# A change to a kernel

A Trainium2 kernel in raw Bass. Each change is traced through the code before it is run; then its result is given, and at the end why.

## The inputs

From the reference program:

~~~python
kernel_name = 'mk_macaron_d2_jaxref_r4_19f759'
~~~

The reference program's inputs, by name, type and shape:

~~~text
L0_attn_hidden_states: float32 [2, 2048, 256]
L0_attn_Wq: float32 [256, 256]
L0_attn_bq: float32 [256]
L0_attn_Wk: float32 [256, 256]
L0_attn_bk: float32 [256]
L0_attn_Wv: float32 [256, 256]
L0_attn_bv: float32 [256]
L0_attn_W1: float32 [256, 256]
L0_attn_b1: float32 [256]
L0_attn_W2: float32 [256, 16]
L0_attn_b2: float32 [16]
L0_ffn_wg: float32 [256, 8]
L0_ffn_W: float32 [8, 256, 256]
L0_ffn_b: float32 [8, 256]
L1_attn_W_in: float32 [256, 256]
L1_attn_b_in: float32 [256]
L1_attn_W_out: float32 [256, 256]
L1_attn_b_out: float32 [256]
L1_attn_decay: float32 []
L1_attn_mix: float32 []
L1_ffn_Wg: float32 [256, 8]
L1_ffn_bg: float32 [8]
L1_ffn_W1: float32 [8, 256, 256]
L1_ffn_b1: float32 [8, 256]
L1_ffn_W2: float32 [8, 256, 256]
L1_ffn_b2: float32 [8, 256]
~~~

## The kernel

This version passes the check below. Parts that the changes do not touch are left out, as marked.

~~~python
from contextlib import ExitStack
import numpy as np
import concourse.bass as bass
from concourse import mybir
ALU = mybir.AluOpType
ACT = mybir.ActivationFunctionType
AX_X = mybir.AxisListType.X
F32 = mybir.dt.float32
BF16 = mybir.dt.bfloat16
I32 = mybir.dt.int32
P = 128
B, S = 2, 2048
D = 256
KD = D // P
T = B * S
NT = T // P
TB = S // P
E = 8
# ... lines 19 to 24 stand in the diff
LN_EPS = 1e-5
STD_EPS = 1e-6
NORM_MIN = 1e-4
PHASES = ("moe0", "attn", "moe0", "moe1", "mixer", "moe1")
# ... lines 29 to 34 stand in the diff
    def __init__(self, eng, sem):
        self.eng, self.sem, self.n, self.seen = eng, sem, 0, {}
    def wait(self, *ticks):
        for tick in ticks:
            if tick is None:
                continue
            if isinstance(tick, list):
                self.wait(*tick)
                continue
            sem, value = tick
            if self.seen.get(sem.name, 0) < value:
                self.eng.wait_ge(sem, value)
                self.seen[sem.name] = value
    def done(self, instruction):
        instruction.then_inc(self.sem, 1)
        self.n += 1
        return (self.sem, self.n)
    def last(self):
        return (self.sem, self.n) if self.n else None
class Transfers:
    def __init__(self, queue, sems):
        self.queue, self.sems, self.count, self.i = queue, sems, [0] * len(sems), 0
    def start(self, issue):
        k = self.i % len(self.sems)
        self.i += 1
        self.queue.wait((self.sems[k], self.count[k]) if self.count[k] else None)
        issue().then_inc(self.sems[k], 16)
        self.count[k] += 16
        return (self.sems[k], self.count[k])
    def all(self):
        return [(s, c) for s, c in zip(self.sems, self.count) if c]
# ... lines 66 to 68 left out
def build(nc, ctx, a, out):
    def sb(name, shape, dt=F32):
        return ctx.enter_context(nc.sbuf_tensor(name, shape, dt))
# ... lines 72 to 77 left out
    sp = Queue(nc.sync, sem("sp_done"))
    loads = Transfers(sp, [sem(f"load{i}") for i in range(12)])
    stores = Transfers(sp, [sem(f"store{i}") for i in range(8)])
    scatters = Transfers(pool, [sem(f"scatter{i}") for i in range(8)])
    gathers = Transfers(pool, [sem(f"gather{i}") for i in range(8)])
    def load(dst, src, *after):
        sp.wait(*after)
        return loads.start(lambda: nc.sync.dma_start(dst, src))
# ... lines 86 to 116 stand in the diff
    ONESF = sb("ones_f", [P, P])
    HALF = sb("half_col", [P, 1])
# ... lines 119 to 135 stand in the diff
    def take_bank(choice=range(6)):
        choice = list(choice)
        b = choice[turn[0] % len(choice)]
        turn[0] += 1
        pe.wait(bank_free[b])
# ... lines 141 to 161 stand in the diff
                                                  allow_small_or_imprecise_dtypes=True)
    io(REV[:, :], [[-1, E]], E, 0)
# ... lines 164 to 199 stand in the diff
                bn_free[t % 8] = done = dve.done(nc.vector.bn_aggr(MV[:, t, :], STATS[:, t % 8, :]))
            act.wait(done, consts)
            lo, hi = g[0], g[-1] + 1
            root = act.done(nc.scalar.activation(SD[:, lo:hi], MV[:, lo:hi, 1], ACT.Sqrt, bias=EPS[:, 0:1]))
            return lo, hi, root
        pending = statistics(groups[0])
        for i, g in enumerate(groups):
            lo, hi, root = pending
            if i + 1 < len(groups):
                pending = statistics(groups[i + 1])
            dve.wait(root)
            dve.wait(dve.done(nc.vector.reciprocal(RSTD[:, lo:hi], SD[:, lo:hi])))
            for t in g:
                yield t, dve.done(nc.vector.tensor_scalar(dest(t), X[:, t, :], MV[:, t, 0:1], RSTD[:, t:t + 1],
                                                          ALU.subtract, ALU.mult))
# ... lines 215 to 234 stand in the diff
            pair = t // 2
            b = take_bank()
            pe.wait(tick)
# ... lines 238 to 241 left out
            turned = pe.done(ins)
            act.wait(turned, st["xtr_free"][pair % 3])
            evacuated[pair] = bank_free[b] = act.done(nc.scalar.activation(
# ... lines 245 to 370 stand in the diff
        def expert_pair(j):
            e = (2 * j) // (CAP // P)
            b = take_bank()
            pe.wait(xst_ready[j], weights)
# ... lines 375 to 377 left out
                                           start=(k == 0), stop=(k == KD - 1))
            xst_free[j % ring] = pe.done(ins)
            dve.wait(pe.last(), ys_free[j % ring], weights, st["arena_free"])
# ... lines 381 to 389 stand in the diff
            if j + 2 < n_pairs:
                fetch(j + 2)
# ... lines 392 to 402 stand in the diff
            at[0] += n
            assert at[0] <= ARENA_N
            return carve(at[0] - n, n, parts)
        ring = 3
# ... lines 407 to 413 stand in the diff
        YS = part(ring * 2 * D).rearrange("p (r i d) -> p r i d", r=ring, i=2)
        w_of = lambda name, k: a[name][:, k * P:(k + 1) * P, :].rearrange("e p f -> p e f")
        weights = [load(W[:, k, :].rearrange("p (e f) -> p e f", e=E), w_of(name, k), st["arena_free"])
                   for W, name in ((W1, "w1"), (W2, "w2")) for k in range(KD)]
        BR = carve(L1 + 2 * KD * E * D + E * D, E * D, 1)
        PART = carve(L1 + 2 * KD * E * D + 2 * E * D, E * D // 2, 1).bitcast(BF16)
        for n, name in enumerate(("b1", "b2")):
            got = load(BR, a[name], st["arena_free"], dve.last() if n else None)
            dve.wait(got, st["arena_free"])
            for i in range(3):
                dve.wait(dve.done(nc.vector.tensor_copy(PART, BR)))
                placed = load(B3[n][i:i + 1, :], PART, dve.last())
                if i < 2:
                    dve.wait(dve.done(nc.vector.tensor_tensor(BR, BR, PART, ALU.subtract)))
# ... lines 428 to 453 stand in the diff
            act.wait(*after)
            return act.done(nc.scalar.activation(o, i, ACT.Copy))
        def copy_dve(o, i, *after):
            dve.wait(*after)
            return dve.done(nc.vector.tensor_copy(o, i))
        def layer(j, SRC, W, bias, src):
            r = j % ring
            b = take_bank()
# ... lines 462 to 468 stand in the diff
                    nc.tensor.matmul(psum[b][:, i * D:(i + 1) * D], SRC[:, r, i, k, :], W[:, k, where],
                                     start=(k == 0), stop=False)
# ... lines 471 to 474 left out
        def first(j):
            b = layer(j, XST, W1, B3[0], "xst")
            act.wait(pe.last(), free["hs"][j % ring])
            ready["hs"][j] = bank_free[b] = act.done(nc.scalar.activation(
                HS[:, j % ring, :, :].rearrange("p i d -> p (i d)"), psum[b][:, :], ACT.Gelu))
        def second(j):
            b = layer(j, HT, W2, B3[1], "ht")
# ... lines 482 to 489 stand in the diff
            if 0 <= j - 1 < n_pairs:
                turn_pair(j - 1, "xs", "xst", XS, XST, copy_act)
            if 0 <= j - 2 < n_pairs:
                first(j - 2)
# ... lines 494 to 503 stand in the diff
        dve.wait(st["xn_free"])
        def dest(t):
            pair = (t - batch * TB) // 2
            dve.wait(st["xtr_free"][pair % 3])
            return LNR[:, pair % 3, t % 2, :]
        for t, tick in layernorm(list(range(batch * TB, (batch + 1) * TB)), dest):
            if t % 2 == 0:
                continue
            pair = (t - batch * TB) // 2
            b = take_bank()
            pe.wait(tick, consts)
# ... lines 515 to 519 left out
            act.wait(pe.last())
            bank_free[b] = act.done(nc.scalar.activation(
                XT[:, :, 2 * pair * P:2 * (pair + 1) * P], psum[b][:, :].rearrange("p (k c) -> p k c", k=KD), ACT.Copy))
            ticks[2 * pair] = ticks[2 * pair + 1] = bank_free[b]
# ... lines 524 to 529 stand in the diff
        at = [0]
        def part(n, parts=P):
            at[0] += n
            assert at[0] <= ARENA_N, at[0]
            return carve(at[0] - n, n, parts)
        VOP_F = part(TB * H * VP // 2)
        VOP = VOP_F.bitcast(BF16).rearrange("p (t h c) -> p t h c", t=TB, h=H)
# ... lines 537 to 541 left out
        HM = VOP_F[:, 0:2 * H * D].rearrange("p (s h l d) -> p s h l d", s=2, h=H, l=S // P)
# ... lines 543 to 564 left out
        free = st["arena_free"]
# ... lines 566 to 572 left out
        for q in (pe, dve, act):
            q.wait(wt, free)
        pool.wait(free)
# ... lines 576 to 583 left out
        def prepare(batch):
# ... lines 585 to 588 left out
            dve.wait(dve.done(nc.vector.tensor_reduce(MEANS, XT[:, :, :], AX_X, ALU.add)))
# ... lines 590 to 615 left out
            def turn_rows(i):
                s, c = steps[i]
                pe.wait(by_head[s])
                for half in range(2):
                    b = take_bank()
                    for j in range(2):
                        row = HM[:, s, 4 * c + 2 * half + j, :, :].rearrange("p l d -> p (l d)")
# ... lines 623 to 640 left out
            def score(i):
# ... lines 642 to 703 left out
            for g in range(TB // 4):
# ... lines 705 to 738 left out
                rows = lambda n: VOP[:, tt, :, n * VC:(n + 1) * VC].rearrange("p t h c -> p (t h) c")
                u = U[:, r, :, :, :].rearrange("p t h c -> p (t h) c")
                act.wait(whole, vop_free)
                hi = act.done(nc.scalar.activation(rows(0), u, ACT.Copy))
# ... lines 743 to 747 left out
                lo = dve.done(nc.vector.tensor_tensor(rows(2), u, rows(1), ALU.subtract))
# ... lines 749 to 757 left out
            dve.wait(pe.done(ins), cb_zero, act.last())
            bank_free[b] = dve.done(nc.vector.tensor_copy(CB[0:2 * DH, :], psum[b][0:2 * DH, 0:H]))
            return dict(q_stored=q_stored, z_read=z_read, nkt=nkt, parts=parts_done, cb=bank_free[b])
        def spread_q(hh, info):
            last = [sign_made[k] for k in sign_made if hh - 2 >= 0 and k // TB == hh - 2]
            act_dve = last + (info["z_read"] if hh % H < 2 else [])
            qb_ready[hh] = load(QB[:, hh % 2, :], zq_rows[hh, :].partition_broadcast(P), info["q_stored"], act_dve)
        def sign_tile(hh, kt, info):
            g = hh * TB + kt
            h = hh % H
            after = [qb_ready[hh], pe_tile.get(g - RING)]
            if kt in ACT_KT:
                act.wait(after, info["nkt"], info["parts"])
                sign_made[g] = act.done(nc.scalar.activation(SG[:, g % RING, :], QB[:, hh % 2, :], ACT.Sign,
                                                             bias=NKT[:, kt, h:h + 1]))
            else:
                dve.wait(after, info["nkt"], info["parts"])
                sign_made[g] = dve.done(nc.vector.tensor_scalar(SG[:, g % RING, :], QB[:, hh % 2, :], KTM[:, kt, h:h + 1],
                                                                0.5, ALU.is_gt, ALU.subtract))
        def accumulate(hh, kt, chunks, info):
            g = hh * TB + kt
            pe.wait(sign_made[g], info["parts"])
            for c in chunks:
                b = bank_of(hh, c)
                if kt == 0:
                    pe.wait(bank_free[b])
# ... lines 784 to 793 left out
        turned, summed = {}, {}
        def turn_back(hh, c):
            b = 6 + c % 2
            pe.wait(evac[hh, c], bank_free[b])
# ... lines 798 to 803 left out
        def sum_parts(hh, c):
            b = 6 + c % 2
            dve.wait(turned[hh, c], a_free[hh % 2])
# ... lines 807 to 810 left out
        def norm_first(hh):
# ... lines 812 to 814 left out
            pool.wait(pool.done(nc.gpsimd.tensor_tensor(N1[:, r, :], A[:, r, :, 2 * DH], q, ALU.mult)))
            norm[hh] = pool.done(nc.gpsimd.tensor_tensor(N2[:, r, :], N1[:, r, :], A[:, r, :, 2 * DH + 1], ALU.subtract))
            pool.wait(pool.done(nc.gpsimd.tensor_tensor(CT, A[:, r, :, 0:DH], q.unsqueeze(2).broadcast_to([P, TB, DH]),
                                                        ALU.mult)))
            pool.wait(pool.done(nc.gpsimd.tensor_tensor(CT, CT, A[:, r, :, DH:2 * DH], ALU.subtract)))
# ... lines 820 to 824 left out
        def add_context(hh):
            r, batch, h = hh % 2, hh // H, hh % H
            pool.wait(norm[hh])
            pool.wait(pool.done(nc.gpsimd.tensor_tensor(CT, CT, N1[:, r, :].unsqueeze(2).broadcast_to([P, TB, DH]), ALU.mult)))
# ... lines 829 to 841 left out
        for batch in range(B):
# ... lines 843 to 864 left out
            for t in range(batch * TB, (batch + 1) * TB):
                x_ready[t] = pool.last()
# ... lines 867 to 872 stand in the diff
        def part(n, parts=P):
            at[0] += n
            assert at[0] <= ARENA_N, at[0]
            return carve(at[0] - n, n, parts)
# ... lines 877 to 885 left out
        free = st["arena_free"]
# ... lines 887 to 892 left out
        for q in (pe, dve, act):
            q.wait(wt, free)
        dve.wait(dve.done(nc.vector.tensor_scalar(SCAL[:, 2:3], SCAL[:, 1:2], -1.0, 1.0, ALU.mult, ALU.add)))
        dve.wait(dve.done(nc.vector.memset(SHIFT[:, :, 0:1], 0.0)))
        tmp_free = [None] * 4
        for batch in range(B):
            xt = transposed(batch, XT, dve.last())
            dve.wait(xt, pe.last())
            dve.wait(dve.done(nc.vector.tensor_scalar(SHIFT[:, :, 1:S + 1], XT[:, :, :], SCAL[:, 2:3], None, ALU.mult)))
# ... lines 902 to 907 left out
            for m in range(KD):
                for c in range(S // BANK):
# ... lines 910 to 913 left out
                    act.wait(pe.done(ins), dve.last() if batch else None)
                    bank_free[b] = act.done(nc.scalar.activation(HT[:, m, c * BANK:(c + 1) * BANK], psum[b][:, :], ACT.Relu,
                                                                 bias=BIN[:, m:m + 1]))
                dve.wait(bank_free[b])
# ... lines 918 to 920 left out
            for pair in range(TB // 2):
# ... lines 922 to 933 left out
                pool.wait(bank_free[b])
                tmp_free[r] = pool.done(nc.gpsimd.tensor_tensor(X[:, t:t + 2, :], X[:, t:t + 2, :], TMPO[:, r, :, :], ALU.add))
                x_ready[t] = x_ready[t + 1] = tmp_free[r]
        st["xn_free"] = [pe.last(), dve.last()]
# ... lines 938 to 943 stand in the diff
    sp.wait(stores.all(), loads.all())
def kernel(**inputs):
# ... lines 946 to 948 left out
    column = lambda v: np.ascontiguousarray(v.reshape(KD, P).T)
# ... lines 950 to 970 left out
~~~

## The check

Each version is built for the chip and then run in the instruction-level simulator with its race detector on. The run must end, and the outputs must be finite and agree with the reference within bounds. A version can fail by a data race, a semaphore race, a deadlock, NaN or inf, wrong values, a read of memory that it has not written, or a refusal by the build. The simulator fills memory that was never written with NaN and refuses most reads of bytes that still belong to an earlier tile. The race detector takes semaphore waits and drains, with what follows from them, as order. Queue order serves between TensorE's matmuls and transposes, except in the row-tile case below; on another engine it does not order a compute instruction's write after an earlier compute instruction's read, whatever the distance. It also counts as data races, when nothing orders them, two engines on one PSUM bank and 32-partition quadrant, reads included; two matmuls from different row tiles of one tiling mode into one bank and quadrant; and two Pool instructions in which different Q7 cores both read or both write the same 16 partitions, the cores being counted from each operand's start partition. A wait on an engine's compute instruction covers its earlier compute instructions. Most reads of SBUF or PSUM bytes last written under another tensor's name are refused, padding included.

## Change 1, to the kernel above

~~~diff
--- before.py
+++ after.py
@@ -19,6 +19,10 @@
 CAP = T // E
 NJ0 = T // P
 NJ1 = 40
+RW = D + 1
+REGION = T + P
+SPARE = E * REGION
+GROUPS = ((0, 8), (8, 24), (24, 32))
 H = 16
 DH = D // H
 BANK = 512
@@ -29,6 +33,7 @@
 VC = 2 * DH + 2
 VP = 3 * VC
 RING = 6
+RING_X = 5
 AHEAD = 5
 ACT_KT = (1, 4, 6, 9, 11, 14)
 class Queue:
@@ -86,31 +91,32 @@
     def store(dst, src, *after):
         sp.wait(*after)
         return stores.start(lambda: nc.sync.dma_start(dst, src))
-    slots = nc.dram_tensor("slot_rows", [2 * T, D], F32, kind="Internal").ap()
-    y0 = nc.dram_tensor("moe0_rows", [NJ0 * P, D], F32, kind="Internal").ap()
-    y1 = nc.dram_tensor("moe1_rows", [NJ1 * P, D], F32, kind="Internal").ap()
+    dram = lambda name, rows, width: nc.dram_tensor(name, [rows, width], F32, kind="Internal").ap()
+    empty0 = dram("moe0_empty_slots", T, RW)
+    slots0 = dram("moe0_slots", 2 * T, RW)
+    slots1 = dram("moe1_slots", SPARE + (NJ1 - NT) * P, RW)
+    y_rows = dram("expert_rows", T + NJ1 * P, D)
     zq_rows = nc.dram_tensor("q_rows", [B * H, S], F32, kind="Internal").ap()
     X = sb("residual", [P, NT, D])
-    XN = sb("normed", [P, NT, D])
+    XN = sb("normed", [P, NT, RW])
     XTR = sb("normed_T", [P, 3, 2, KD, P])
     STATS = sb("ln_stats", [P, 8, 6])
     MV = sb("ln_mean_var", [P, NT, 2])
     SD = sb("ln_std", [P, NT])
     RSTD = sb("ln_rstd", [P, NT])
-    LG = sb("logits", [P, E, NT])
-    SC = sb("score", [P, E, NT])
-    OHF = sb("onehot", [P, E, NT])
-    OHB = sb("onehot_bf", [P, E, NT], BF16)
-    POS = sb("position", [P, E, NT])
-    CUM = sb("running", [P, E, NT])
-    TMP = sb("route_tmp", [P, E, NT])
+    GM = 16
+    LG, SC, OHF, POS, CUM, TMP = (sb(n, [P, E * GM]) for n in ("logits", "score", "onehot", "position", "running", "route_tmp"))
+    OHB = sb("onehot_bf", [P, E * GM], BF16)
+    CARRY = sb("routed_before", [P, E])
     sm = {n: sb("r_" + n, [P, NT]) for n in ("max", "rank", "den", "gate", "loc", "base", "keep", "slot")}
-    SLOT_S = sb("slot_scatter", [P, NT], I32)
-    SLOT_G = sb("slot_gather", [P, NT], I32)
+    SLOT = sb("slot_of_token", [P, NT], I32)
     CE = sb("tile_counts", [P, 4, E])
-    EXT = sb("expert_cmp", [P, NJ1, E])
-    EXF = sb("expert_f", [P, NJ1])
-    EXI = sb("expert_i", [P, NJ1], I32)
+    LE = sb("tile_cmp", [P, 3, NJ1, E])
+    TJ = sb("tile_f", [P, 4, NJ1])
+    EXI = sb("tile_expert", [P, NJ1], I32)
+    ROWI = sb("tile_row", [P, NJ1], I32)
+    PADI = sb("pad_rows", [P, E], I32)
+    PAD = sb("pad_source", [P, 1, RW])
     IDENT = sb("identity", [P, P])
     UTRI = sb("upper_bf", [P, P], BF16)
     ONESB = sb("ones_bf", [P, P], BF16)
@@ -119,17 +125,19 @@
     EPS = sb("eps", [P, 2])
     REV = sb("rank_of_expert", [P, E])
     ECOL = sb("expert_base", [P, E])
-    RESET = sb("scan_reset", [P, E, NT])
+    RESET = {n: sb(f"scan_reset{n}", [P, E, n]) for n in (8, 16)}
     TRASH = sb("trash_slot", [P, NT])
+    PART_ROW = sb("partition_number", [P, 1])
+    REGCOL = sb("expert_region", [P, E])
+    JROW = sb("tile_spare_row", [P, 2, NJ1])
     M128 = sb("tile_start", [P, NT])
     JCOL = sb("tile_index", [P, NJ1])
     SCH = sb("key_scale", [P, TB, H])
     WG0 = sb("wg0", [P, KD, E])
     WG1 = sb("wg1", [P, KD, E])
     BG1 = sb("bg1", [P, E])
-    ARENA_N = 31400
+    ARENA_N = 31232
     ARENA = sb("arena", [P, ARENA_N])
-    ZERO = XN
     psum = [ctx.enter_context(nc.psum_tensor(f"bank{i}", [P, BANK], F32)) for i in range(8)]
     bank_free = [None] * 8
     turn = [0]
@@ -141,21 +149,32 @@
         return b
     def carve(start, n, parts=P):
         return ARENA[0:parts, start:start + n]
-    nc.gpsimd.memset(ZERO[:, :, :], 0.0)
-    zeroed = pool.done(nc.gpsimd.memset(IDENT[:, :], 0.0))
+    x_rows = a["x"].rearrange("(t p) d -> p t d", p=P)
+    x_ready = [None] * NT
+    for lo, hi in ((0, 4), (4, 8), (8, 16), (16, 24), (24, 32)):
+        tick = load(X[:, lo:hi, :], x_rows[:, lo:hi, :])
+        for t in range(lo, hi):
+            x_ready[t] = tick
+    wg_ready = [load(WG0[:, :, :], a["wg0"].rearrange("(k p) e -> p k e", p=P)),
+                load(WG1[:, :, :], a["wg1"].rearrange("(k p) e -> p k e", p=P)),
+                load(BG1[:, :], a["bg1"].partition_broadcast(P))]
+    nc.gpsimd.memset(IDENT[:, :], 0.0)
     nc.gpsimd.memset(UTRI[:, :], 1.0)
     nc.gpsimd.memset(ONESB[:, :], 1.0)
     nc.gpsimd.memset(ONESF[:, :], 1.0)
     nc.gpsimd.memset(HALF[:, :], 0.5)
     nc.gpsimd.memset(EPS[:, 0:1], LN_EPS)
     nc.gpsimd.memset(EPS[:, 1:2], STD_EPS)
-    nc.gpsimd.memset(RESET[:, :, :], 1.0)
+    nc.gpsimd.memset(PAD[:, :, :], 0.0)
+    for n in RESET:
+        nc.gpsimd.memset(RESET[n][:, :, :], 1.0)
     pool.wait(pool.done(nc.gpsimd.memset(SCH[:, :, :], 2.0)))
     nc.gpsimd.affine_select(out=IDENT[:, :], in_=IDENT[:, :], compare_op=ALU.not_equal, fill=1.0, base=0,
                             pattern=[[-1, P]], channel_multiplier=1)
     nc.gpsimd.affine_select(out=UTRI[:, :], in_=UTRI[:, :], compare_op=ALU.is_ge, fill=0.0, base=-1,
                             pattern=[[1, P]], channel_multiplier=-1)
-    nc.gpsimd.memset(RESET[:, :, 0:1], 0.0)
+    for n in RESET:
+        nc.gpsimd.memset(RESET[n][:, :, 0:1], 0.0)
     for t in ACT_KT:
         nc.gpsimd.memset(SCH[:, t, :], 1.0)
     io = lambda ap, pat, base, cm: nc.gpsimd.iota(ap, pattern=pat, base=base, channel_multiplier=cm,
@@ -164,36 +183,51 @@
     io(ECOL[:, :], [[CAP, E]], 0, 0)
     io(TRASH[:, :], [[P, NT]], T, 1)
     io(M128[:, :], [[P, NT]], 0, 0)
-    consts = pool.done(io(JCOL[:, :], [[1, NJ1]], 0, 0))
-    slots_zeroed = [
-        store(slots[0:T, :].rearrange("(t p) d -> p t d", p=P), ZERO[:, :, :], zeroed),
-        store(slots[T:NJ1 * P, :].rearrange("(t p) d -> p t d", p=P), ZERO[:, 0:NJ1 - NT, :]),
-    ]
-    x_rows = a["x"].rearrange("(t p) d -> p t d", p=P)
-    x_ready = [None] * NT
-    for g in range(4):
-        tick = load(X[:, 8 * g:8 * g + 8, :], x_rows[:, 8 * g:8 * g + 8, :])
-        for t in range(8 * g, 8 * g + 8):
-            x_ready[t] = tick
-    wg_ready = [load(WG0[:, :, :], a["wg0"].rearrange("(k p) e -> p k e", p=P)),
-                load(WG1[:, :, :], a["wg1"].rearrange("(k p) e -> p k e", p=P)),
-                load(BG1[:, :], a["bg1"].partition_broadcast(P))]
+    io(PART_ROW[:, :], [[0, 1]], 0, 1)
+    io(REGCOL[:, :], [[REGION, E]], 0, 0)
+    number = lambda ap: ap[:, :, D:D + 1].bitcast(I32)[:, :, 0]
+    io(number(PAD), [[0, 1]], T, 1)
+    io(JCOL[:, :], [[1, NJ1]], 0, 0)
+    io(JROW[:, 1, :], [[P, NJ1]], SPARE - NT * P, 0)
+    consts = pool.done(io(JROW[:, 0, :], [[P, NJ1]], 0, 0))
+    tiles = lambda ap: ap.rearrange("(t p) d -> p t d", p=P)
+    EMPTY = carve(ARENA_N - NT * RW, NT * RW).rearrange("p (t d) -> p t d", d=RW)
+    pool.wait(pool.done(nc.gpsimd.memset(EMPTY, 0.0)))
+    emptied = pool.done(io(number(EMPTY), [[P, NT]], T, 1))
+    first_slots = store(tiles(slots0[0:T, :]), EMPTY, emptied)
+    empty_made = []
+    def fill_scratch():
+        spares = EMPTY[:, 0:NJ1 - NT, :]
+        empty_made.append(store(tiles(empty0), EMPTY))
+        ready = [store(tiles(slots1[SPARE:SPARE + (NJ1 - NT) * P, :]), spares),
+                 store(tiles(y_rows[0:T, :]), EMPTY[:, :, 0:D])]
+        st["slots_free"] = ready[:1]
+        st["y_free"] = ready
     st = {
-        "xn_free": list(slots_zeroed),
-        "slots_written": list(slots_zeroed),
-        "slots_read": [],
-        "y_read": [],
+        "xn_free": [],
+        "empty0": first_slots,
+        "slots_free": [],
+        "y_free": [],
         "arena_free": [],
         "xtr_free": [None] * 3,
     }
     def everything():
         return [q.last() for q in (pe, dve, act, pool)] + loads.all() + stores.all() + scatters.all() + gathers.all()
+    def empty_slots():
+        sp.wait(st["slots_free"], empty_made)
+        st["empty0"] = stores.start(lambda: nc.sync.dma_start(slots0[0:T, :], empty0))
+    x_pending = [None] * NT
+    def current(t):
+        if x_pending[t] is not None:
+            update, x_pending[t] = x_pending[t], None
+            update()
+        return x_ready[t]
     def layernorm(tiles, dest, group=8):
         groups = [tiles[i:i + group] for i in range(0, len(tiles), group)]
         def statistics(g):
             ticks = []
             for t in g:
-                dve.wait(x_ready[t], bn_free[t % 8])
+                dve.wait(current(t), bn_free[t % 8])
                 ticks.append(dve.done(nc.vector.bn_stats(STATS[:, t % 8, :], X[:, t, :])))
             for t, tick in zip(g, ticks):
                 dve.wait(tick)
@@ -215,20 +249,96 @@
     bn_free = [None] * 8
     def route(kind, WG):
         dve.wait(st["xn_free"])
-        logit_bank = 7
-        pe.wait(bank_free[logit_bank], wg_ready, consts)
-        normed = [None] * NT
-        evacuated = {}
+        pool.wait(st["xn_free"])
+        numbered = pool.done(nc.gpsimd.iota(number(XN), pattern=[[P, NT]], base=0, channel_multiplier=1))
+        pe.wait(bank_free[6], bank_free[7], wg_ready, consts)
+        normed, evacuated, logits_made = [None] * NT, {}, {}
+        slots = slots0 if kind == "moe0" else slots1
+        dve.wait(st.get("carry_read"))
+        dve.wait(dve.done(nc.vector.memset(CARRY[:, :], 0.0)), consts)
         def logits(pair):
             slot = pair % 3
-            pe.wait(evacuated[pair])
+            group = [i for i, (lo, hi) in enumerate(GROUPS) if lo <= 2 * pair < hi][0]
+            bank = 6 + group % 2
+            pe.wait(evacuated[pair], bank_free[bank])
             for i in range(2):
-                t = 2 * pair + i
+                t = 2 * pair + i - GROUPS[group][0]
                 for k in range(KD):
-                    ins = nc.tensor.matmul(psum[logit_bank][:, t * E:(t + 1) * E], XTR[:, slot, i, k, :], WG[:, k, :],
+                    ins = nc.tensor.matmul(psum[bank][:, t * E:(t + 1) * E], XTR[:, slot, i, k, :], WG[:, k, :],
                                            start=(k == 0), stop=(k == KD - 1))
-            st["xtr_free"][slot] = pe.done(ins)
-        for t, tick in layernorm(list(range(NT)), lambda t: XN[:, t, :]):
+            st["xtr_free"][slot] = logits_made[group] = pe.done(ins)
+        def step(ins):
+            dve.wait(dve.done(ins))
+        def place(group):
+            lo, hi = GROUPS[group]
+            n = hi - lo
+            view = lambda ap: ap[:, 0:E * n].rearrange("p (e t) -> p e t", e=E)
+            line = lambda ap: ap[:, 0:E * n]
+            by_tile = lambda ap: ap[:, 0:E * n].rearrange("p (e t) -> p t e", e=E)
+            over_e = lambda ap: ap[:, lo:hi].unsqueeze(1).broadcast_to([P, E, n])
+            over_t = lambda ap: ap.unsqueeze(2).broadcast_to([P, E, n])
+            col = {name: ap[:, lo:hi] for name, ap in sm.items()}
+            bank = 6 + group % 2
+            dve.wait(logits_made[group])
+            raw = psum[bank][:, 0:n * E].rearrange("p (t e) -> p e t", e=E)
+            if kind == "moe1":
+                step(nc.vector.tensor_tensor(view(LG), raw, over_t(BG1[:, :]), ALU.add))
+            else:
+                step(nc.vector.tensor_copy(view(LG), raw))
+            bank_free[bank] = dve.last()
+            step(nc.vector.tensor_reduce(col["max"], by_tile(LG), AX_X, ALU.max))
+            step(nc.vector.tensor_tensor(view(TMP), view(LG), over_e(sm["max"]), ALU.is_equal))
+            step(nc.vector.tensor_tensor(view(SC), view(TMP), over_t(REV[:, :]), ALU.mult))
+            step(nc.vector.tensor_reduce(col["rank"], by_tile(SC), AX_X, ALU.max))
+            step(nc.vector.tensor_tensor(view(OHB), view(SC), over_e(sm["rank"]), ALU.is_equal))
+            pe.wait(dve.last())
+            b = take_bank()
+            before, total = psum[b][:, 0:E * n], psum[b][:, E * n:2 * E * n]
+            nc.tensor.matmul(before, UTRI[:, :], line(OHB), start=True, stop=True)
+            counted = pe.done(nc.tensor.matmul(total, ONESB[:, :], line(OHB), start=True, stop=True))
+            step(nc.vector.tensor_copy(line(OHF), line(OHB)))
+            grown = None
+            if kind == "moe0":
+                step(nc.vector.tensor_tensor(view(TMP), view(LG), over_e(sm["max"]), ALU.subtract))
+                act.wait(dve.last())
+                grown = act.done(nc.scalar.activation(line(SC), line(TMP), ACT.Exp))
+            dve.wait(counted, grown)
+            step(nc.vector.tensor_tensor_scan(line(CUM), RESET[n][:, :, :].rearrange("p e t -> p (e t)"), total, 0.0,
+                                              ALU.mult, ALU.add))
+            step(nc.vector.tensor_tensor(line(POS), line(CUM), total, ALU.subtract))
+            step(nc.vector.tensor_tensor(line(POS), line(POS), before, ALU.add))
+            bank_free[b] = dve.last()
+            step(nc.vector.tensor_tensor(view(POS), view(POS), over_t(CARRY[:, :]), ALU.add))
+            step(nc.vector.tensor_tensor(CARRY[:, :], CARRY[:, :], view(CUM)[:, :, n - 1], ALU.add))
+            if kind == "moe0":
+                step(nc.vector.tensor_tensor(view(TMP), view(OHF), view(POS), ALU.mult))
+                step(nc.vector.tensor_reduce(col["loc"], by_tile(TMP), AX_X, ALU.add))
+                step(nc.vector.tensor_tensor(view(TMP), view(OHF), over_t(ECOL[:, :]), ALU.mult))
+                step(nc.vector.tensor_reduce(col["base"], by_tile(TMP), AX_X, ALU.add))
+                step(nc.vector.tensor_scalar(col["keep"], col["loc"], float(CAP), None, ALU.is_lt))
+                step(nc.vector.tensor_tensor(col["slot"], col["loc"], col["base"], ALU.add))
+                step(nc.vector.tensor_tensor(col["base"], col["slot"], TRASH[:, lo:hi], ALU.subtract))
+                step(nc.vector.tensor_tensor(col["base"], col["base"], col["keep"], ALU.mult))
+                step(nc.vector.tensor_tensor(SLOT[:, lo:hi], col["base"], TRASH[:, lo:hi], ALU.add))
+                slots_ready = dve.last()
+                step(nc.vector.tensor_reduce(col["den"], by_tile(SC), AX_X, ALU.add))
+                step(nc.vector.reciprocal(col["gate"], col["den"]))
+                step(nc.vector.tensor_tensor(col["gate"], col["gate"], col["keep"], ALU.mult))
+                step(nc.vector.tensor_scalar(col["gate"], col["gate"], 0.5, None, ALU.mult))
+            else:
+                step(nc.vector.tensor_tensor(view(POS), view(POS), over_t(REGCOL[:, :]), ALU.add))
+                step(nc.vector.tensor_tensor(view(TMP), view(OHF), view(POS), ALU.mult))
+                step(nc.vector.tensor_reduce(col["slot"], by_tile(TMP), AX_X, ALU.add))
+                step(nc.vector.tensor_copy(SLOT[:, lo:hi], col["slot"]))
+                slots_ready = dve.last()
+            pool.wait(slots_ready, numbered, st["slots_free"], st["empty0"] if kind == "moe0" else None)
+            for t in range(lo, hi):
+                pool.wait(normed[t])
+                scatters.start(lambda: nc.gpsimd.indirect_dma_start(
+                    out=slots, out_offset=bass.IndirectOffsetOnAxis(ap=SLOT[:, t:t + 1], axis=0),
+                    in_=XN[:, t, :], in_offset=None))
+        pending = list(range(len(GROUPS)))
+        for t, tick in layernorm(list(range(NT)), lambda t: XN[:, t, 0:D]):
             normed[t] = tick
             if t % 2 == 0:
                 continue
@@ -245,126 +355,95 @@
                 XTR[:, pair % 3, :, :, :].rearrange("p i k c -> p (i k c)"), psum[b][:, :], ACT.Copy))
             if pair >= 1:
                 logits(pair - 1)
+            if pending and t + 1 >= GROUPS[pending[0]][1] + 4:
+                place(pending.pop(0))
         logits(NT // 2 - 1)
-        last_logits = pe.last()
-        def step(ins):
-            dve.wait(dve.done(ins))
-        by_tile = lambda ap: ap.rearrange("p e t -> p t e")
-        over_e = lambda ap: ap.unsqueeze(1).broadcast_to([P, E, NT])
-        over_t = lambda ap: ap.unsqueeze(2).broadcast_to([P, E, NT])
-        dve.wait(last_logits)
-        raw = psum[logit_bank][:, 0:NT * E].rearrange("p (t e) -> p e t", e=E)
-        if kind == "moe1":
-            step(nc.vector.tensor_tensor(LG[:, :, :], raw, over_t(BG1[:, :]), ALU.add))
-        else:
-            step(nc.vector.tensor_copy(LG[:, :, :], raw))
-        bank_free[logit_bank] = dve.last()
-        step(nc.vector.tensor_reduce(sm["max"][:, :], by_tile(LG[:, :, :]), AX_X, ALU.max))
-        step(nc.vector.tensor_tensor(TMP[:, :, :], LG[:, :, :], over_e(sm["max"][:, :]), ALU.is_equal))
-        step(nc.vector.tensor_tensor(SC[:, :, :], TMP[:, :, :], over_t(REV[:, :]), ALU.mult))
-        step(nc.vector.tensor_reduce(sm["rank"][:, :], by_tile(SC[:, :, :]), AX_X, ALU.max))
-        step(nc.vector.tensor_tensor(OHB[:, :, :], SC[:, :, :], over_e(sm["rank"][:, :]), ALU.is_equal))
-        pe.wait(dve.last())
-        b = take_bank()
-        flat = OHB[:, :, :].rearrange("p e t -> p (e t)")
-        nc.tensor.matmul(psum[b][:, 0:E * NT], UTRI[:, :], flat, start=True, stop=True)
-        counted = pe.done(nc.tensor.matmul(psum[b][:, E * NT:2 * E * NT], ONESB[:, :], flat, start=True, stop=True))
-        step(nc.vector.tensor_copy(OHF[:, :, :], OHB[:, :, :]))
+        while pending:
+            place(pending.pop(0))
         if kind == "moe0":
-            step(nc.vector.tensor_tensor(TMP[:, :, :], LG[:, :, :], over_e(sm["max"][:, :]), ALU.subtract))
-            act.wait(dve.last())
-            grown = act.done(nc.scalar.activation(SC[:, :, :], TMP[:, :, :], ACT.Exp))
-        before, total = psum[b][:, 0:E * NT], psum[b][:, E * NT:2 * E * NT]
-        line = lambda ap: ap[:, :, :].rearrange("p e t -> p (e t)")
-        dve.wait(counted)
-        step(nc.vector.tensor_tensor_scan(line(CUM), line(RESET), total, 0.0, ALU.mult, ALU.add))
-        step(nc.vector.tensor_tensor(line(POS), line(CUM), total, ALU.subtract))
-        step(nc.vector.tensor_tensor(line(POS), line(POS), before, ALU.add))
-        bank_free[b] = dve.last()
-        slots_ready = {}
-        if kind == "moe0":
-            dve.wait(grown)
-            step(nc.vector.tensor_reduce(sm["den"][:, :], by_tile(SC[:, :, :]), AX_X, ALU.add))
-            step(nc.vector.tensor_tensor(TMP[:, :, :], OHF[:, :, :], POS[:, :, :], ALU.mult))
-            step(nc.vector.tensor_reduce(sm["loc"][:, :], by_tile(TMP[:, :, :]), AX_X, ALU.add))
-            step(nc.vector.tensor_tensor(TMP[:, :, :], OHF[:, :, :], over_t(ECOL[:, :]), ALU.mult))
-            step(nc.vector.tensor_reduce(sm["base"][:, :], by_tile(TMP[:, :, :]), AX_X, ALU.add))
-            step(nc.vector.tensor_scalar(sm["keep"][:, :], sm["loc"][:, :], float(CAP), None, ALU.is_lt))
-            step(nc.vector.tensor_tensor(sm["slot"][:, :], sm["loc"][:, :], sm["base"][:, :], ALU.add))
-            step(nc.vector.tensor_tensor(sm["base"][:, :], sm["slot"][:, :], TRASH[:, :], ALU.subtract))
-            step(nc.vector.tensor_tensor(sm["base"][:, :], sm["base"][:, :], sm["keep"][:, :], ALU.mult))
-            step(nc.vector.tensor_tensor(SLOT_S[:, :], sm["base"][:, :], TRASH[:, :], ALU.add))
-            step(nc.vector.tensor_tensor(SLOT_G[:, :], sm["slot"][:, :], sm["keep"][:, :], ALU.mult))
-            slots_ready = dve.last()
-            step(nc.vector.reciprocal(sm["gate"][:, :], sm["den"][:, :]))
-            step(nc.vector.tensor_tensor(sm["gate"][:, :], sm["gate"][:, :], sm["keep"][:, :], ALU.mult))
-            step(nc.vector.tensor_scalar(sm["gate"][:, :], sm["gate"][:, :], 0.5, None, ALU.mult))
-            return normed, slots_ready, slots_ready, None
-        cnt = CUM[:, :, NT - 1:NT].broadcast_to([P, E, NT])
-        step(nc.vector.tensor_tensor(TMP[:, :, :], cnt, over_e(M128[:, :]), ALU.is_gt))
-        step(nc.vector.tensor_reduce(CE[:, 0, :], TMP[:, :, :], AX_X, ALU.add))
+            return scatters.all(), dve.last()
+        over_j = lambda ap: ap.unsqueeze(1).broadcast_to([P, NJ1, E])
+        tile_j = JCOL[:, :].unsqueeze(2).broadcast_to([P, NJ1, E])
+        cnt = CARRY[:, :]
+        counts = LE[:, 0, 0:NT, :].rearrange("p t e -> p e t")
+        step(nc.vector.tensor_tensor(CE[:, 0, :], cnt, REGCOL[:, :], ALU.add))
+        step(nc.vector.tensor_scalar(PADI[:, :], CE[:, 0, :], PART_ROW[:, 0:1], None, ALU.add))
+        pool.wait(dve.last())
+        for e in range(E):
+            scatters.start(lambda: nc.gpsimd.indirect_dma_start(
+                out=slots, out_offset=bass.IndirectOffsetOnAxis(ap=PADI[:, e:e + 1], axis=0),
+                in_=PAD[:, 0, :], in_offset=None))
+        step(nc.vector.tensor_tensor(counts, cnt.unsqueeze(2).broadcast_to([P, E, NT]),
+                                     M128[:, :].unsqueeze(1).broadcast_to([P, E, NT]), ALU.is_gt))
+        step(nc.vector.tensor_reduce(CE[:, 0, :], counts, AX_X, ALU.add))
         step(nc.vector.tensor_tensor_scan(CE[:, 1, :], ONESF[:, 0:E], CE[:, 0, :], 0.0, ALU.mult, ALU.add))
         step(nc.vector.tensor_tensor(CE[:, 2, :], CE[:, 1, :], CE[:, 0, :], ALU.subtract))
-        step(nc.vector.tensor_scalar(CE[:, 3, :], CE[:, 2, :], float(P), None, ALU.mult))
-        step(nc.vector.tensor_tensor(POS[:, :, :], POS[:, :, :], over_t(CE[:, 3, :]), ALU.add))
-        step(nc.vector.tensor_tensor(TMP[:, :, :], OHF[:, :, :], POS[:, :, :], ALU.mult))
-        step(nc.vector.tensor_reduce(sm["slot"][:, :], by_tile(TMP[:, :, :]), AX_X, ALU.add))
-        step(nc.vector.tensor_copy(SLOT_S[:, :], sm["slot"][:, :]))
-        slots_ready = dve.last()
-        step(nc.vector.tensor_tensor(EXT[:, :, :], CE[:, 1, :].unsqueeze(1).broadcast_to([P, NJ1, E]),
-                                     JCOL[:, :].unsqueeze(2).broadcast_to([P, NJ1, E]), ALU.is_le))
-        step(nc.vector.tensor_reduce(EXF[:, :], EXT[:, :, :], AX_X, ALU.add))
-        step(nc.vector.tensor_scalar(EXI[:, :], EXF[:, :], float(E - 1), None, ALU.min))
-        return normed, slots_ready, slots_ready, dve.last()
-    def scatter_rows(normed, slots_ready):
-        pool.wait(slots_ready, st["slots_read"], st["slots_written"], consts)
+        step(nc.vector.tensor_tensor(LE[:, 1, :, :], over_j(CE[:, 1, :]), tile_j, ALU.is_le))
+        step(nc.vector.tensor_reduce(TJ[:, 0, :], LE[:, 1, :, :], AX_X, ALU.add))
+        step(nc.vector.tensor_scalar(EXI[:, :], TJ[:, 0, :], float(E - 1), None, ALU.min))
+        step(nc.vector.tensor_scalar(CE[:, 3, :], CE[:, 2, :], -float(P), None, ALU.mult))
+        step(nc.vector.tensor_tensor(CE[:, 3, :], CE[:, 3, :], REGCOL[:, :], ALU.add))
+        step(nc.vector.tensor_tensor(LE[:, 2, :, :], over_j(CE[:, 2, :]), tile_j, ALU.is_le))
+        step(nc.vector.tensor_tensor(LE[:, 0, :, :], LE[:, 2, :, :], LE[:, 1, :, :], ALU.subtract))
+        step(nc.vector.tensor_reduce(TJ[:, 1, :], LE[:, 0, :, :], AX_X, ALU.add))
+        step(nc.vector.tensor_tensor(LE[:, 2, :, :], LE[:, 0, :, :], over_j(CE[:, 3, :]), ALU.mult))
+        step(nc.vector.tensor_reduce(TJ[:, 2, :], LE[:, 2, :, :], AX_X, ALU.add))
+        step(nc.vector.tensor_tensor(TJ[:, 3, :], JROW[:, 0, :], JROW[:, 1, :], ALU.subtract))
+        step(nc.vector.tensor_tensor(TJ[:, 3, :], TJ[:, 3, :], TJ[:, 1, :], ALU.mult))
+        step(nc.vector.tensor_tensor(TJ[:, 3, :], TJ[:, 3, :], JROW[:, 1, :], ALU.add))
+        step(nc.vector.tensor_tensor(ROWI[:, :], TJ[:, 3, :], TJ[:, 2, :], ALU.add))
+        return scatters.all(), dve.last()
+    def return_rows(YS_tile, number_of, *after):
+        pool.wait(*after, st["y_free"])
+        return gathers.start(lambda: nc.gpsimd.indirect_dma_start(
+            out=y_rows, out_offset=bass.IndirectOffsetOnAxis(ap=number_of, axis=0), in_=YS_tile, in_offset=None))
+    def add_rows(scale):
+        back = gathers.all()
+        last = []
+        for g in range(4):
+            got = load(XN[:, 8 * g:8 * g + 8, 0:D], tiles(y_rows[8 * g * P:8 * (g + 1) * P, :]), back)
+            last.append(got)
+            for t in range(8 * g, 8 * g + 8):
+                def update(t=t, got=got):
+                    dve.wait(got)
+                    x_ready[t] = dve.done(nc.vector.scalar_tensor_tensor(
+                        out=X[:, t, :], in0=XN[:, t, 0:D], scalar=scale(t), in1=X[:, t, :], op0=ALU.mult, op1=ALU.add))
+                x_pending[t] = update
+        st["y_free"] = last
+        st["xn_free"] = []
+    def add_everything():
         for t in range(NT):
-            pool.wait(normed[t])
-            scatters.start(lambda: nc.gpsimd.indirect_dma_start(
-                out=slots, out_offset=bass.IndirectOffsetOnAxis(ap=SLOT_S[:, t:t + 1], axis=0),
-                in_=XN[:, t, :], in_offset=None))
-        st["slots_written"] = scatters.all()
-        return scatters.all()
-    def gather_rows(rows, index, stored, scattered, scale):
-        pool.wait(stored, scattered)
-        ticks = []
-        for t in range(NT):
-            ticks.append(gathers.start(lambda: nc.gpsimd.indirect_dma_start(
-                out=XN[:, t, :], out_offset=None, in_=rows,
-                in_offset=bass.IndirectOffsetOnAxis(ap=index[:, t:t + 1], axis=0))))
-        for t in range(NT):
-            dve.wait(ticks[t])
-            x_ready[t] = dve.done(nc.vector.scalar_tensor_tensor(
-                out=X[:, t, :], in0=XN[:, t, :], scalar=scale(t), in1=X[:, t, :], op0=ALU.mult, op1=ALU.add))
-        st["y_read"] = gathers.all()
-        st["xn_free"] = [x_ready[NT - 1]]
+            current(t)
     def moe0():
         WT = carve(0, KD * E * D).rearrange("p (k e f) -> p k e f", k=KD, e=E)
         BB = carve(4096, E * D).rearrange("p (e f) -> p e f", e=E)
         ring = 3
-        XS = carve(6144, ring * 2 * D).rearrange("p (r i d) -> p r i d", r=ring, i=2)
-        XST = carve(6144 + 1536, ring * 2 * D).rearrange("p (r i k c) -> p r i k c", r=ring, i=2, k=KD)
-        YS = carve(6144 + 3072, ring * 2 * D).rearrange("p (r i d) -> p r i d", r=ring, i=2)
+        XS = carve(9216, RING_X * 2 * RW).rearrange("p (r i d) -> p r i d", r=RING_X, i=2)
+        XST = carve(6144, ring * 2 * D).rearrange("p (r i k c) -> p r i k c", r=ring, i=2, k=KD)
+        YS = carve(6144 + 1536, ring * 2 * D).rearrange("p (r i d) -> p r i d", r=ring, i=2)
         weights = [load(WT[:, k, :, :], a["w0t"][:, k * P:(k + 1) * P, :].rearrange("e p f -> p e f"), st["arena_free"])
                    for k in range(KD)]
         weights.append(load(BB[:, :, :], a["b0"].partition_broadcast(P)))
-        normed, slots_ready, index_ready, _ = route("moe0", WG0)
-        gate_ready = dve.last()
-        scattered = scatter_rows(normed, slots_ready)
-        xs_free, xst_free, ys_free = [None] * ring, [None] * ring, [None] * ring
+        if st["empty0"] is None:
+            empty_slots()
+        if not empty_made:
+            fill_scratch()
+        scattered, gate_ready = route("moe0", WG0)
+        st["empty0"] = None
+        xs_free, xst_free, ys_free = [None] * RING_X, [None] * ring, [None] * ring
         n_pairs = NJ0 // 2
-        rows = lambda ap, j: ap[2 * j * P:2 * (j + 1) * P, :].rearrange("(i p) d -> p i d", p=P)
-        xs_ready, xst_ready, stored = {}, {}, []
+        xs_ready, xst_ready = {}, {}
         def fetch(j):
-            xs_ready[j] = load(XS[:, j % ring, :, :], rows(slots, j), scattered, xs_free[j % ring])
+            xs_ready[j] = load(XS[:, j % RING_X, :, :], tiles(slots0[2 * j * P:2 * (j + 1) * P, :]), scattered,
+                               xs_free[j % RING_X])
         def turn_pair(j):
             b = take_bank()
             pe.wait(xs_ready[j])
             for i in range(2):
                 for k in range(KD):
                     ins = nc.tensor.transpose(psum[b][:, (2 * i + k) * P:(2 * i + k + 1) * P],
-                                              XS[:, j % ring, i, k * P:(k + 1) * P], IDENT[:, :])
-            xs_free[j % ring] = pe.done(ins)
+                                              XS[:, j % RING_X, i, k * P:(k + 1) * P], IDENT[:, :])
+            pe.done(ins)
             act.wait(pe.last(), xst_free[j % ring], st["arena_free"])
             xst_ready[j] = bank_free[b] = act.done(nc.scalar.activation(
                 XST[:, j % ring, :, :, :].rearrange("p i k c -> p (i k c)"), psum[b][:, :], ACT.Copy))
@@ -381,9 +460,10 @@
             bank_free[b] = dve.done(nc.vector.tensor_tensor(
                 YS[:, j % ring, :, :], psum[b][:, :].rearrange("p (i f) -> p i f", i=2),
                 BB[:, e, :].unsqueeze(1).broadcast_to([P, 2, D]), ALU.add))
-            ys_free[j % ring] = store(rows(y0, j), YS[:, j % ring, :, :], bank_free[b], st["y_read"])
-            stored.append(ys_free[j % ring])
-        for j in range(min(2, n_pairs)):
+            ys_free[j % ring] = [return_rows(YS[:, j % ring, i, :], XS[:, j % RING_X, i, D:D + 1].bitcast(I32),
+                                             bank_free[b], xs_ready[j]) for i in range(2)]
+            xs_free[j % RING_X] = ys_free[j % ring]
+        for j in range(2):
             fetch(j)
         turn_pair(0)
         for j in range(n_pairs):
@@ -392,11 +472,9 @@
             if j + 1 < n_pairs:
                 turn_pair(j + 1)
             expert_pair(j)
-        st["slots_read"] = list(xs_ready.values())[-12:]
-        dve.wait(gate_ready)
-        pool.wait(index_ready)
-        gather_rows(y0, SLOT_G, stored[-8:], scattered, lambda t: sm["gate"][:, t:t + 1])
-    L1 = 10752
+        st["slots_free"] = scattered + list(xs_ready.values())[-12:]
+        add_rows(lambda t: sm["gate"][:, t:t + 1])
+    L1 = 9216 + RING_X * 2 * RW
     def moe1():
         at = [L1]
         def part(n, parts=P):
@@ -407,7 +485,7 @@
         W1 = part(KD * E * D).rearrange("p (k n) -> p k n", k=KD)
         W2 = part(KD * E * D).rearrange("p (k n) -> p k n", k=KD)
         B3 = [part(E * D // 2, 3).bitcast(BF16) for _ in range(2)]
-        XS = part(ring * 2 * D).rearrange("p (r i d) -> p r i d", r=ring, i=2)
+        XS = part(RING_X * 2 * RW).rearrange("p (r i d) -> p r i d", r=RING_X, i=2)
         XST = part(ring * 2 * D).rearrange("p (r i k c) -> p r i k c", r=ring, i=2, k=KD)
         HS = part(ring * 2 * D).rearrange("p (r i d) -> p r i d", r=ring, i=2)
         HT = part(ring * 2 * D).rearrange("p (r i k c) -> p r i k c", r=ring, i=2, k=KD)
@@ -428,26 +506,33 @@
                 dve.wait(placed)
                 weights.append(placed)
         scratch_free = weights[-1]
-        normed, slots_ready, index_ready, experts_ready = route("moe1", WG1)
-        scattered = scatter_rows(normed, slots_ready)
+        if not empty_made:
+            fill_scratch()
+        scattered, tiles_ready = route("moe1", WG1)
         n_pairs = NJ1 // 2
-        rows = lambda ap, j: ap[2 * j * P:2 * (j + 1) * P, :].rearrange("(i p) d -> p i d", p=P)
-        free = {n: [None] * ring for n in ("xs", "xst", "hs", "ht", "ys")}
+        free = {n: [None] * RING_X for n in ("xs", "xst", "hs", "ht", "ys")}
         ready = {n: {} for n in ("xs", "xst", "hs", "ht")}
-        stored, column = [], {}
+        column = {}
         act.wait(scratch_free)
         dve.wait(scratch_free)
         def fetch(j):
-            ready["xs"][j] = load(XS[:, j % ring, :, :], rows(slots, j), scattered, free["xs"][j % ring], scratch_free)
+            sp.wait(tiles_ready)
+            ready["xs"][j] = []
+            for i in range(2):
+                row = nc.sync.value_load(ROWI[0:1, 2 * j + i:2 * j + i + 1], min_val=0, max_val=SPARE + (NJ1 - NT - 1) * P)
+                ready["xs"][j].append(load(XS[:, j % RING_X, i, :], slots1[bass.ds(row, P), :], scattered,
+                                           free["xs"][j % RING_X], scratch_free))
         def turn_pair(j, src, dst, SRC, DST, copy):
-            r = j % ring
+            r, rs = j % ring, j % (RING_X if src == "xs" else ring)
             b = take_bank()
             pe.wait(ready[src][j])
             for i in range(2):
                 for k in range(KD):
                     ins = nc.tensor.transpose(psum[b][:, (2 * i + k) * P:(2 * i + k + 1) * P],
-                                              SRC[:, r, i, k * P:(k + 1) * P], IDENT[:, :])
-            free[src][r] = pe.done(ins)
+                                              SRC[:, rs, i, k * P:(k + 1) * P], IDENT[:, :])
+            turned = pe.done(ins)
+            if src != "xs":
+                free[src][r] = turned
             ready[dst][j] = bank_free[b] = copy(DST[:, r, :, :, :].rearrange("p i k c -> p (i k c)"), psum[b][:, :],
                                                 pe.last(), free[dst][r])
         def copy_act(o, i, *after):
@@ -462,7 +547,7 @@
             pe.wait(ready[src][j], weights)
             for i in range(2):
                 if (j, i) not in column:
-                    pe.wait(experts_ready)
+                    pe.wait(tiles_ready)
                     column[j, i] = nc.tensor.value_load(EXI[0:1, 2 * j + i:2 * j + i + 1], min_val=0, max_val=E - 1) * D
                 where = bass.ds(column[j, i], D)
                 for k in range(KD):
@@ -482,8 +567,9 @@
             dve.wait(pe.last(), free["ys"][j % ring])
             bank_free[b] = dve.done(nc.vector.tensor_copy(YS[:, j % ring, :, :].rearrange("p i d -> p (i d)"),
                                                           psum[b][:, :]))
-            free["ys"][j % ring] = store(rows(y1, j), YS[:, j % ring, :, :], bank_free[b], st["y_read"])
-            stored.append(free["ys"][j % ring])
+            free["ys"][j % ring] = free["xs"][j % RING_X] = [
+                return_rows(YS[:, j % ring, i, :], XS[:, j % RING_X, i, D:D + 1].bitcast(I32),
+                            bank_free[b], ready["xs"][j]) for i in range(2)]
         for j in range(n_pairs + 3):
             if j < n_pairs:
                 fetch(j)
@@ -494,10 +580,10 @@
             if 0 <= j - 3 < n_pairs:
                 turn_pair(j - 3, "hs", "ht", HS, HT, copy_dve)
                 second(j - 3)
-        st["slots_read"] = list(ready["xs"].values())[-12:]
-        pool.wait(index_ready)
-        gather_rows(y1, SLOT_S, stored[-8:], scattered, lambda t: 0.5)
+        st["slots_free"] = scattered + [x for j in range(n_pairs - 6, n_pairs) for x in ready["xs"][j]]
+        add_rows(lambda t: 0.5)
     def transposed(batch, XT, xt_free):
+        act.wait([x_ready[t] for t in range(NT)])
         LNR = XTR[:, :, :, :, :].rearrange("p r i k c -> p r i (k c)")
         ticks = [None] * TB
         act.wait(xt_free)
@@ -524,6 +610,9 @@
         return ticks
     def attention():
         xn = XN[:, :, :].rearrange("p t d -> p (t d)")
+        add_everything()
+        if "moe0" in PHASES[PHASES.index("attn"):]:
+            empty_slots()
         XT = xn[:, 0:4096].rearrange("p (k n) -> p k n", k=KD)
         PT = xn[:, 4096:6144].rearrange("p (r m n) -> p r m n", r=2, m=KD)
         GT = xn[:, 6144:8192].rearrange("p (r m n) -> p r m n", r=2, m=KD)
@@ -867,6 +956,7 @@
         st["xn_free"] = [pe.last(), act.last()]
     def mixer():
         xn = XN[:, :, :].rearrange("p t d -> p (t d)")
+        add_everything()
         XT = xn[:, 0:4096].rearrange("p (k n) -> p k n", k=KD)
         INP = xn[:, 4096:8192].rearrange("p (k n) -> p k n", k=KD)
         at = [0]
@@ -938,6 +1028,7 @@
     for phase in PHASES:
         {"moe0": moe0, "attn": attention, "moe1": moe1, "mixer": mixer}[phase]()
         st["arena_free"] = everything()
+    add_everything()
     o_rows = out.rearrange("(t p) d -> p t d", p=P)
     for g in range(4):
         store(o_rows[:, 8 * g:8 * g + 8, :], X[:, 8 * g:8 * g + 8, :], [x_ready[t] for t in range(8 * g, 8 * g + 8)])
~~~

### Trace

1. The diff by hunk.
- Constants: `RW = 257`, `REGION = 4224`, `SPARE = 33792`, `GROUPS`, `RING_X = 5`.
- DRAM: `empty0`, `slots0`, `slots1`, `y_rows`. `XN` widens to `RW`, the routing tensors go flat, new index tensors appear, `ARENA_N = 31232`.
- Setup: loads move first, the `ZERO` memset goes, `EMPTY` is carved at the arena's end, new iotas.
- `fill_scratch`, `empty_slots`, `x_pending`/`current`.
- `route`: iota into `number(XN)`, logits in banks 6 and 7, `place` per group with the scatters inside, pad scatters, `ROWI`.
- `return_rows` scatters `YS` to `y_rows`; `add_rows` loads into `XN` and defers the update of `X`.
- `moe0`, `moe1`: `XS` rings of 5, `L1`, `value_load` on SP.
- `transposed`, `attention`, `mixer`, tail: one ACT wait, `add_everything()`, `empty_slots()`.

2. Space. `XN` gains 128 B. The six routing tensors fall from 1024 B to 512 B each (−3072 B), `LE` takes 3840 B against 1280 B for `EXT`, `PAD` adds 1028 B, the arena loses 672 B. The net change is under 1 KiB. In `moe0`, `XS` spans 9216 to 11786 = `L1`. In `moe1` the parts add up to 11786 + 8192 + 2048 + 2570 + 4·1536 = 30740 ≤ 31232. The parts of `attention` are not printed.

3. `EMPTY` covers arena 23008 to 31232. Pool waits on its memset, the iota gives `emptied`, and `first_slots` waits on it, so SP holds that tick for the `fill_scratch` stores as well. `moe0` uses nothing above 11786. Later arena writers wait on `arena_free`, which includes `stores.all()`.

4. `moe0`, first trip. `place(0)` is issued at t = 11, after `logits(4)`, so `logits_made[0]` is pair 3. Pair 12 (group 2, bank 6) waits on `bank_free[6]`, set in `place(0)`. `place(1)` comes at t = 27. The scatters wait on `slots_ready`, `numbered`, `slots_free`, `empty0` and `normed[t]`. Slots stay below 2T = 8192, and kept slots are unique. `RESET[n]` exists for n = 8, 16, 8. The two counting matmuls use disjoint columns, at most 256, each with start and stop. The scan and both `POS` operations read one PSUM input each.

5. Does ACT's `Exp` into `SC` race with DVE? `act.wait(dve.last())` covers the earlier reads of `SC`, and `dve.wait(counted, grown)` precedes the rewrite of `TMP`. `OHB` is rewritten in the next group after DVE has passed `counted`.

6. The `XS` ring in `moe0`. `fetch(j + 2)` waits on `xs_free[(j+2) % 5]`, the `return_rows` ticks of pair j − 3. Those scatters waited on `bank_free[b]`, which follows the matmuls and the transposes of that pair, so the PE read is covered. With j = 3, `fetch(5)` waits on pair 0, issued three trips earlier; no cycle forms. Empty slots carry number T + slot, below 8192 ≤ 9216 rows, unique.

7. `add_rows` loads into `XN[:, :, 0:D]` after `gathers.all()`. Each gather follows a fetch that waited on `scattered`, so the scatters' reads of `XN` are done. The number column is untouched.

8. Attention reuses `xn` flat, now with rows of 257. `add_everything()` issues 32 DVE updates that read `XN`. ACT writes `XT = xn[0:4096]` after `act.wait([x_ready[t] ...])`, all 32 ticks, which is the line that orders it. `PT` and `GT` writers are not printed; they depend on `XT`, so on those ticks. `empty_slots()` waits on `slots_free` (all fetches of `slots0`) and `empty_made`. `xn[0:8192]` overwrites number columns; `route` renumbers them.

9. Is the renumbering iota ordered in the second `moe0`? `pool.wait(st["xn_free"])` takes `[pe.last(), act.last()]` from attention. DVE reads `XT` in `tensor_reduce(MEANS, XT...)`; Pool has since waited on DVE results through `norm_first` and `add_context`, whose waits are partly left out. The passing dependency from `prepare` to Pool's final `x_ready` runs through those later DVE ticks.

10. `moe1` after `moe0`: `xn_free = []`, and the updates are pending. The iota writes column 256 only. Earlier readers of that column are the scatters; Pool waited on `xs_ready[j]` in `return_rows`, which follow `scattered`. The earlier writer is Pool's own iota, whose tick `numbered` it waited on. The `add_rows` loads touch columns 0:256, other bytes.

11. Deferred update inside `statistics`: `current(t)` issues the update reading `XN[:, t, 0:D]`, then `dve.wait` takes its tick, so the later normalised write to the same row is ordered. `sm["gate"]` is read by pending updates while `route("moe1")` runs; `place` writes `gate` only for `moe0`, and no `moe0` follows an MoE phase directly.

12. `CARRY` memset: `st.get("carry_read")` is always None. Earlier reads of `CARRY` are all `step`s, which wait on their own tick. `SLOT`, `PADI`, `ROWI` are rewritten a phase later. DVE waits on `arena_free` at the start of `moe1` and in `expert_pair`; for the second `moe0`, DVE passed `wt, free` in attention, which include `scatters.all()`. The SP register loads of `ROWI` precede DMAs that use the register, and those DMAs are in `loads.all()`.

13. Pad scatters. `PADI = cnt + e·4224 + p`, at most 4096 + 127 within a region. Token rows lie at 0 to cnt − 1, pad rows at cnt to cnt + 127, so they are disjoint. A tile of expert e reads rows up to ⌈cnt/128⌉·128 − 1 ≤ cnt + 126, all written. Tile counts add to at least 32, so unused tiles have j ≥ 32 and read `SPARE + (j − 32)·128`, at most the declared `max_val`, filled from `spares`.

14. Duplicate destination rows? `PAD` and spare tile 0 both carry numbers T + p. A partial tile reads pad rows 0 to k, unique within one DMA. Across DMAs, the last tile of expert 0 and the last tile of expert 1 both scatter to `y_rows[T + 0]`, since any expert whose count is not a multiple of 128 has pad row 0 in its last tile.

15. Are those two writes ordered? `return_rows` waits on `bank_free[b]`, `ready["xs"][j]` and `y_free`. `gathers.start` waits on the transfer 8 places back. With about 512 tokens per expert, last tiles lie 4 or 5 apart, fewer than 8. Another chain: the DVE copy of pair j waits on `free["ys"][j % 3]`, the gathers of pair j − 3, so tiles at least 3 pairs apart are ordered, and also pair j − 4 by the ring. Tiles 4 or 5 apart can be 2 pairs apart: tiles 4 and 9 are pairs 2 and 4. The fetch of pair 4 waits on pair −1. No wait links them. The Trainium skill, "DMA: Bandwidth & Descriptors", states that the same queue does not order two DMAs; only the completion semaphore does.

16. With uneven routing some neighbouring experts have 4 tiles or fewer, or end adjacent to spare tile 32 (numbers T + p), which when used follows the last expert's final tile directly. Eight partial tiles make such a pair near certain. The rows are never read, so values stay right.

17. Weighing. Steps 2 to 13 close. Step 15 leaves unordered DRAM writes to `y_rows[T:T+128]` from two scatters in the first `moe1`. Other concurrent scatters to disjoint rows already pass, which suggests tracking by row or none for indirect targets; the Trainium skill does not say which. The printed lines show overlapping writes with no order, so a data race is the forecast, met ahead of any value check.

Verdict before the run: it fails with a data race (chance of passing: 42 in 100).

### Result

The version failed with a data race.

~~~text
RaceCondition: Single-core race (core 0)
WRITE(expert_rows) without proper synchronization with prior op WRITE(expert_rows) that updates gather6 to 144, but this WRITE only waited on gather6 >= 128. Both are SDMA packets (numbered per (queue, engine) ring, over the whole run, in the order their producers registered them): prior is packet #174 on SWDGE queue 0 (qPoolDynamic) engine 5; current is packet #177 on SWDGE queue 0 (qPoolDynamic) engine 0: different SDMA engines of one queue, and nothing but a waited semaphore orders packets across engines. Remedy: wait the earlier DMA's semaphore before issuing the later one, or keep every p [cut]
Prior Instruction I-11307 :  PL DMACopy out=[dt.float32@expert_rows_set:[[256, 9216], [1, 256]]] in=[dt.float32@arena_set+29204:[[31232, 128], [1, 256]], dt.int32@arena_set+23824:[[31232, 128], [1, 1]], R[Pool_last_index_11305]] queue=qPoolDynamic mode=Copy oob_is_err=True cce_op=AluOpType.bypass single_packet=False ant_dge_precooked=False  update:S[gather6]+=16
Current Instruction I-11483 :  PL DMACopy out=[dt.float32@expert_rows_set:[[256, 9216], [1, 256]]] in=[dt.float32@arena_set+29972:[[31232, 128], [1, 256]], dt.int32@arena_set+24595:[[31232, 128], [1, 1]], R[Pool_last_index_11481]] queue=qPoolDynamic mode=Copy oob_is_err=True cce_op=AluOpType.bypass single_packet=False ant_dge_precooked=False  update:S[gather1]+=16
~~~

## Trying a fix

Steps 14 and 15 found it: prior I-11307 (gather6 to 144, YS at 29204) returns tile 6, current I-11483 (gather1, YS at 29972) tile 9. The remedy text is cut. Every expert's pad rows and every spare tile need numbers of their own; `expert_rows` has room.

~~~diff
--- before.py
+++ after.py
@@ -117,5 +117,5 @@
     ROWI = sb("tile_row", [P, NJ1], I32)
     PADI = sb("pad_rows", [P, E], I32)
-    PAD = sb("pad_source", [P, 1, RW])
+    PAD = sb("pad_source", [P, D + E])
     IDENT = sb("identity", [P, P])
     UTRI = sb("upper_bf", [P, P], BF16)
@@ -166,5 +166,5 @@
     nc.gpsimd.memset(EPS[:, 0:1], LN_EPS)
     nc.gpsimd.memset(EPS[:, 1:2], STD_EPS)
-    nc.gpsimd.memset(PAD[:, :, :], 0.0)
+    nc.gpsimd.memset(PAD[:, :], 0.0)
     for n in RESET:
         nc.gpsimd.memset(RESET[n][:, :, :], 1.0)
@@ -187,5 +187,5 @@
     io(REGCOL[:, :], [[REGION, E]], 0, 0)
     number = lambda ap: ap[:, :, D:D + 1].bitcast(I32)[:, :, 0]
-    io(number(PAD), [[0, 1]], T, 1)
+    io(PAD[:, D:D + E].bitcast(I32), [[P, E]], T, 1)
     io(JCOL[:, :], [[1, NJ1]], 0, 0)
     io(JROW[:, 1, :], [[P, NJ1]], SPARE - NT * P, 0)
@@ -198,5 +198,5 @@
     empty_made = []
     def fill_scratch():
-        spares = EMPTY[:, 0:NJ1 - NT, :]
+        spares = EMPTY[:, E:E + NJ1 - NT, :]
         empty_made.append(store(tiles(empty0), EMPTY))
         ready = [store(tiles(slots1[SPARE:SPARE + (NJ1 - NT) * P, :]), spares),
@@ -373,5 +373,5 @@
             scatters.start(lambda: nc.gpsimd.indirect_dma_start(
                 out=slots, out_offset=bass.IndirectOffsetOnAxis(ap=PADI[:, e:e + 1], axis=0),
-                in_=PAD[:, 0, :], in_offset=None))
+                in_=PAD[:, e:e + RW], in_offset=None))
         step(nc.vector.tensor_tensor(counts, cnt.unsqueeze(2).broadcast_to([P, E, NT]),
                                      M128[:, :].unsqueeze(1).broadcast_to([P, E, NT]), ALU.is_gt))
~~~

Expert e's pads now carry T + 128e + p and the spares start at T + 1024, so all numbers in `moe1` differ and stay below T + 2048. `PAD` grows by only 28 bytes per partition. Its shifted windows put earlier numbers into pad data as tiny finite floats, whose results nobody reads. The main risk is a later fault in `mixer` or the second `moe1` that this race hid. Chance of passing: 81 in 100.

The patched version passed the check.

The run confirms that numbers of their own end the race, and nothing hidden behind it surfaced; no chip ran the patched version. The patch cures the overlap without an added wait: the indirect scatters and both `RING_X` rings stay. Its price is 28 bytes per partition in `PAD` and rows T to T + 2047 as dead targets in `moe1`. The move of `spares` was not tested alone.

## Why change 1 failed

The deciding rule is in the Trainium skill ("DMA: Bandwidth & Descriptors"): the same queue does not order the writes of two DMAs; a wait on the first one's completion semaphore does. Before the change each pair of tiles was stored to its own `rows(y1, j)`, so no two stores of one `moe1` met. `add_rows` loads only rows below T, so by the code the raced rows are never read and only the checker objects (chip not run).

The trace in hindsight. Steps 14 and 15 decided it: shared pad numbers and no wait between nearby scatters.

Step 15, "last tiles lie 4 or 5 apart", was a guess at the routing; the reported tiles are three apart, in pairs 3 and 4. Its "pair j − 4 by the ring" does not hold of the `XS` ring, which has `RING_X = 5` slots, so that `fetch(j)` waits on pair j − 5. Pair j − 4 is ordered all the same, through the DVE copy of pair j − 1, which waits on its `ys` ticks.

Step 16, that spare tile 32 "follows the last expert's final tile directly" as a clash, is false. Tile 32 is spare only when exactly 32 tiles are used; every count is then a multiple of 128 and no pad row is fetched. That second clash exists in neither the failing nor the patched version. With pads numbered T + 128e + p, though, unmoved spares could have clashed with the pads of later experts, which is why `spares` moved too.

Step 17's doubt is settled: indirect targets are checked by row, since the same `out=y_rows` passes with distinct numbers. Steps 8 and 9 rested on left-out lines.

To carry over. When a change replaces fixed-address stores with indirect scatters, list the indices that padding and dummy rows carry. Check that no two scatters without a semaphore wait between them can name the same row, even one that is never read.
